# Filler transposes on the tensor engine around the phase boundary and the first pipelined turns

A Trainium2 kernel in raw Bass, reviewed for correctness before it was run.

## The reference

~~~python
import numpy as np
import jax
import jax.numpy as jnp
def _softmax(x, axis=-1):
    return jax.nn.softmax(x, axis=axis)
def _gelu(x):
    return jax.nn.gelu(x, approximate=True)
def _silu(x):
    return jax.nn.silu(x)
def _sigmoid(x):
    return jax.nn.sigmoid(x)
def _layernorm(x, axis=-1, eps=1e-05):
    m = jnp.mean(x, axis=axis, keepdims=True)
    v = jnp.var(x, axis=axis, keepdims=True)
    return (x - m) / jnp.sqrt(v + eps)
def _scatter_add(tgt, idx, src, axis=0):
    return tgt.at[idx].add(src)
def _segment_sum(src, seg, n):
    return jax.ops.segment_sum(src, seg, n)
kernel_name = 'mk_gps_d1_gnn_r8_305a37'
def setup_inputs(seed: int=0):
    np.random.seed(seed)
    _w = jnp.asarray
    def _rec_inputs():
        import jax
        import jax.numpy as jnp
        _gk = jax.random.key(seed)
        x = -0.0003713 + 1 * jax.random.normal(jax.random.fold_in(_gk, 1), (12500, 256), jnp.float32)
        src = jax.random.randint(jax.random.fold_in(_gk, 2), (200000,), 0, 12500, jnp.int32)
        dst = jnp.minimum((12500 * jax.random.uniform(jax.random.fold_in(_gk, 3), (200000,)) ** 2.0).astype(jnp.int32), 99999)
        _o = jnp.argsort(dst, stable=True)
        src = src[_o]
        dst = dst[_o]
        return (x, src, dst)
    x, src, dst = _rec_inputs()
    def _L0_gnn_setup():
        import jax, jax.numpy as jnp
        import numpy as np
        N, IN_CH, HEADS, OUT_CH, E = (6250, 256, 4, 64, 100000)
        key = jax.random.key(seed)
        k1, k2, k3, k4, k5 = jax.random.split(key, 5)
        x = jax.random.normal(k1, (N, IN_CH), dtype=jnp.float32)
        edge_index = jax.random.randint(k2, (2, E), 0, N, dtype=jnp.int64)
        bw = float(np.sqrt(6.0 / (IN_CH + HEADS * OUT_CH)))
        ba = float(np.sqrt(6.0 / (HEADS + OUT_CH)))
        weight = jax.random.uniform(k3, (IN_CH, HEADS * OUT_CH), jnp.float32, -bw, bw)
        attn_l = jax.random.uniform(k4, (HEADS, OUT_CH), jnp.float32, -ba, ba)
        attn_r = jax.random.uniform(k5, (HEADS, OUT_CH), jnp.float32, -ba, ba)
        return {'x': x, 'edge_index': edge_index, 'weight': weight, 'attn_l': attn_l, 'attn_r': attn_r}
    _L0_gnn_all = _L0_gnn_setup()
    _L0_gnn_in = {k: v for k, v in _L0_gnn_all.items() if k in ('weight', 'attn_l', 'attn_r')}
    del _L0_gnn_all
    def _L0_mix_setup():
        import jax, jax.numpy as jnp
        import numpy as np
        NHEAD = 8
        ATT_EPS = 1e-06
        LN_EPS = 1e-05
        def _layernorm(x, g, b):
            mu = jnp.mean(x, axis=-1, keepdims=True)
            var = jnp.mean(jnp.square(x - mu), axis=-1, keepdims=True)
            return (x - mu) * jax.lax.rsqrt(var + LN_EPS) * g + b
        key = jax.random.key(seed)
        ks = jax.random.split(key, 7)
        N, L, C = (4, 2048, 256)
        s = 1.0 / np.sqrt(C)
        return {'x': jax.random.normal(ks[0], (N, L, C), jnp.float32), 'Wq': jax.random.normal(ks[1], (C, C), jnp.float32) * s, 'Wk': jax.random.normal(ks[2], (C, C), jnp.float32) * s, 'Wv': jax.random.normal(ks[3], (C, C), jnp.float32) * s, 'Wm': jax.random.normal(ks[4], (C, C), jnp.float32) * s, 'W1': jax.random.normal(ks[5], (2 * C, 2 * C), jnp.float32) * (1.0 / np.sqrt(2 * C)), 'W2': jax.random.normal(ks[6], (2 * C, C), jnp.float32) * (1.0 / np.sqrt(2 * C)), 'g1': jnp.ones((C,), jnp.float32), 'b1': jnp.zeros((C,), jnp.float32), 'g2': jnp.ones((C,), jnp.float32), 'b2': jnp.zeros((C,), jnp.float32)}
    _L0_mix_all = _L0_mix_setup()
    _L0_mix_in = {k: v for k, v in _L0_mix_all.items() if k in ('Wq', 'Wk', 'Wv', 'Wm', 'W1', 'W2', 'g1', 'b1', 'g2', 'b2')}
    del _L0_mix_all
    def _L0_ffn_setup():
        import jax, jax.numpy as jnp
        import numpy as np
        B, A = (512, 8)
        IN, OUT = (256, 256)
        SH1, SH2 = (256, 128)
        EH1, EH2 = (128, 64)
        E, TOPK = (4, 2)
        def _shared_mlp(x, W1, b1, W2, b2, W3, b3):
            h = jax.nn.relu(x @ W1 + b1)
            h = jax.nn.relu(h @ W2 + b2)
            return h @ W3 + b3
        def _experts_mlp(x, eW1, eb1, eW2, eb2, eW3, eb3):
            h = jax.nn.relu(jnp.einsum('baf,efh->ebah', x, eW1) + eb1[:, None, None, :])
            h = jax.nn.relu(jnp.einsum('ebah,ehg->ebag', h, eW2) + eb2[:, None, None, :])
            o = jnp.einsum('ebag,ego->ebao', h, eW3) + eb3[:, None, None, :]
            return jnp.moveaxis(o, 0, -1)
        key = jax.random.key(seed)
        ks = jax.random.split(key, 16)
        s = 0.05
        return {'x': jax.random.normal(ks[0], (B, A, IN), jnp.float32), 'sW1': jax.random.normal(ks[1], (IN, SH1), jnp.float32) * s, 'sb1': jnp.zeros((SH1,), jnp.float32), 'sW2': jax.random.normal(ks[2], (SH1, SH2), jnp.float32) * s, 'sb2': jnp.zeros((SH2,), jnp.float32), 'sW3': jax.random.normal(ks[3], (SH2, OUT), jnp.float32) * s, 'sb3': jnp.zeros((OUT,), jnp.float32), 'eW1': jax.random.normal(ks[4], (E, IN, EH1), jnp.float32) * s, 'eb1': jnp.zeros((E, EH1), jnp.float32), 'eW2': jax.random.normal(ks[5], (E, EH1, EH2), jnp.float32) * s, 'eb2': jnp.zeros((E, EH2), jnp.float32), 'eW3': jax.random.normal(ks[6], (E, EH2, OUT), jnp.float32) * s, 'eb3': jnp.zeros((E, OUT), jnp.float32), 'gW': jax.random.normal(ks[7], (IN, E), jnp.float32) * s, 'gb': jnp.zeros((E,), jnp.float32)}
    _L0_ffn_all = _L0_ffn_setup()
    _L0_ffn_in = {k: v for k, v in _L0_ffn_all.items() if k in ('sW1', 'sb1', 'sW2', 'sb2', 'sW3', 'sb3', 'eW1', 'eb1', 'eW2', 'eb2', 'eW3', 'eb3', 'gW', 'gb')}
    del _L0_ffn_all
    return {'x': x, 'src': src, 'dst': dst, 'L0_gnn_weight': _L0_gnn_in['weight'], 'L0_gnn_attn_l': _L0_gnn_in['attn_l'], 'L0_gnn_attn_r': _L0_gnn_in['attn_r'], 'L0_mix_Wq': _L0_mix_in['Wq'], 'L0_mix_Wk': _L0_mix_in['Wk'], 'L0_mix_Wv': _L0_mix_in['Wv'], 'L0_mix_Wm': _L0_mix_in['Wm'], 'L0_mix_W1': _L0_mix_in['W1'], 'L0_mix_W2': _L0_mix_in['W2'], 'L0_mix_g1': _L0_mix_in['g1'], 'L0_mix_b1': _L0_mix_in['b1'], 'L0_mix_g2': _L0_mix_in['g2'], 'L0_mix_b2': _L0_mix_in['b2'], 'L0_ffn_sW1': _L0_ffn_in['sW1'], 'L0_ffn_sb1': _L0_ffn_in['sb1'], 'L0_ffn_sW2': _L0_ffn_in['sW2'], 'L0_ffn_sb2': _L0_ffn_in['sb2'], 'L0_ffn_sW3': _L0_ffn_in['sW3'], 'L0_ffn_sb3': _L0_ffn_in['sb3'], 'L0_ffn_eW1': _L0_ffn_in['eW1'], 'L0_ffn_eb1': _L0_ffn_in['eb1'], 'L0_ffn_eW2': _L0_ffn_in['eW2'], 'L0_ffn_eb2': _L0_ffn_in['eb2'], 'L0_ffn_eW3': _L0_ffn_in['eW3'], 'L0_ffn_eb3': _L0_ffn_in['eb3'], 'L0_ffn_gW': _L0_ffn_in['gW'], 'L0_ffn_gb': _L0_ffn_in['gb']}
def reference(x, src, dst, L0_gnn_weight, L0_gnn_attn_l, L0_gnn_attn_r, L0_mix_Wq, L0_mix_Wk, L0_mix_Wv, L0_mix_Wm, L0_mix_W1, L0_mix_W2, L0_mix_g1, L0_mix_b1, L0_mix_g2, L0_mix_b2, L0_ffn_sW1, L0_ffn_sb1, L0_ffn_sW2, L0_ffn_sb2, L0_ffn_sW3, L0_ffn_sb3, L0_ffn_eW1, L0_ffn_eb1, L0_ffn_eW2, L0_ffn_eb2, L0_ffn_eW3, L0_ffn_eb3, L0_ffn_gW, L0_ffn_gb):
    import jax
    import jax.numpy as jnp
    def _L0_gnn_ref(x, edge_index, weight, attn_l, attn_r):
        import jax, jax.numpy as jnp
        import numpy as np
        N, IN_CH, HEADS, OUT_CH, E = (6250, 256, 4, 64, 100000)
        heads, out_ch = attn_l.shape
        n = x.shape[0]
        xt = jnp.matmul(x, weight).reshape(-1, heads, out_ch)
        row, col = (edge_index[0], edge_index[1])
        alpha_l = jnp.einsum('ehd,hd->eh', xt[row], attn_l)
        alpha_r = jnp.einsum('ehd,hd->eh', xt[col], attn_r)
        alpha = jax.nn.softmax(jax.nn.leaky_relu(alpha_l + alpha_r, 0.01), axis=1)
        tmp = jnp.einsum('nh,nhd->nd', alpha[:n], xt[col[:n]])
        out = jnp.broadcast_to(tmp[:, None, :], (n, heads, out_ch))
        return out.reshape(n, heads * out_ch)
    def _L0_mix_ref(x, Wq, Wk, Wv, Wm, W1, W2, g1, b1, g2, b2):
        import jax, jax.numpy as jnp
        import numpy as np
        NHEAD = 8
        ATT_EPS = 1e-06
        LN_EPS = 1e-05
        def _layernorm(x, g, b):
            mu = jnp.mean(x, axis=-1, keepdims=True)
            var = jnp.mean(jnp.square(x - mu), axis=-1, keepdims=True)
            return (x - mu) * jax.lax.rsqrt(var + LN_EPS) * g + b
        N, L, C = x.shape
        H = NHEAD
        D = C // H
        q = (x @ Wq).reshape(N, L, H, D)
        k = (x @ Wk).reshape(N, L, H, D)
        v = (x @ Wv).reshape(N, L, H, D)
        Q = jax.nn.elu(q) + 1.0
        K = jax.nn.elu(k) + 1.0
        v = v / L
        KV = jnp.einsum('nshd,nshv->nhdv', K, v)
        Z = 1.0 / (jnp.einsum('nlhd,nhd->nlh', Q, K.sum(axis=1)) + ATT_EPS)
        msg = jnp.einsum('nlhd,nhdv,nlh->nlhv', Q, KV, Z) * L
        msg = msg.reshape(N, L, C) @ Wm
        msg = _layernorm(msg, g1, b1)
        h = jnp.concatenate([x, msg], axis=-1) @ W1
        h = jax.nn.relu(h) @ W2
        msg = _layernorm(h, g2, b2)
        return x + msg
    def _L0_ffn_ref(x, sW1, sb1, sW2, sb2, sW3, sb3, eW1, eb1, eW2, eb2, eW3, eb3, gW, gb):
        import jax, jax.numpy as jnp
        import numpy as np
        B, A = (512, 8)
        IN, OUT = (256, 256)
        SH1, SH2 = (256, 128)
        EH1, EH2 = (128, 64)
        E, TOPK = (4, 2)
        def _shared_mlp(x, W1, b1, W2, b2, W3, b3):
            h = jax.nn.relu(x @ W1 + b1)
            h = jax.nn.relu(h @ W2 + b2)
            return h @ W3 + b3
        def _experts_mlp(x, eW1, eb1, eW2, eb2, eW3, eb3):
            h = jax.nn.relu(jnp.einsum('baf,efh->ebah', x, eW1) + eb1[:, None, None, :])
            h = jax.nn.relu(jnp.einsum('ebah,ehg->ebag', h, eW2) + eb2[:, None, None, :])
            o = jnp.einsum('ebag,ego->ebao', h, eW3) + eb3[:, None, None, :]
            return jnp.moveaxis(o, 0, -1)
        all_out = _experts_mlp(x, eW1, eb1, eW2, eb2, eW3, eb3)
        shared = _shared_mlp(x, sW1, sb1, sW2, sb2, sW3, sb3)
        gates = jax.nn.softmax(x @ gW + gb, axis=-1)
        topv, topi = jax.lax.top_k(gates, TOPK)
        topw = jax.nn.softmax(topv, axis=-1)
        sel = jnp.take_along_axis(all_out, topi[:, :, None, :], axis=-1)
        gated = jnp.sum(sel * topw[:, :, None, :], axis=-1)
        return shared + gated
    edge_index = jnp.stack([src, dst])
    xn = _layernorm(x, axis=-1)
    x = x + _L0_gnn_ref(xn, edge_index, L0_gnn_weight, L0_gnn_attn_l, L0_gnn_attn_r) + _L0_mix_ref(xn[None], L0_mix_Wq, L0_mix_Wk, L0_mix_Wv, L0_mix_Wm, L0_mix_W1, L0_mix_W2, L0_mix_g1, L0_mix_b1, L0_mix_g2, L0_mix_b2)[0]
    x = x + _L0_ffn_ref(_layernorm(x, axis=-1)[None], L0_ffn_sW1, L0_ffn_sb1, L0_ffn_sW2, L0_ffn_sb2, L0_ffn_sW3, L0_ffn_sb3, L0_ffn_eW1, L0_ffn_eb1, L0_ffn_eW2, L0_ffn_eb2, L0_ffn_eW3, L0_ffn_eb3, L0_ffn_gW, L0_ffn_gb)[0]
    return x
_drawn_inputs = setup_inputs
def setup_inputs(seed=0):
    import zlib
    import numpy as np
    out = dict(_drawn_inputs(seed))
    spreads = {'L0_mix_g1': (1.0, 0.2),
     'L0_mix_b1': (0.0, 0.1),
     'L0_mix_g2': (1.0, 0.2),
     'L0_mix_b2': (0.0, 0.1),
     'L0_ffn_sb1': (0.0, 0.8),
     'L0_ffn_sb2': (0.0, 0.445),
     'L0_ffn_sb3': (0.0, 0.1),
     'L0_ffn_eb1': (0.0, 0.8),
     'L0_ffn_eb2': (0.0, 0.8),
     'L0_ffn_eb3': (0.0, 0.286),
     'L0_ffn_gb': (0.0, 0.8)}
    factors = {'L0_ffn_eW1': 3.066, 'L0_ffn_eW2': 2.679}
    for name, (base, spread) in spreads.items():
        noise = np.random.default_rng([zlib.crc32(name.encode()), seed]).standard_normal(out[name].shape)
        drawn = base * np.exp(spread * noise) if base else spread * noise
        out[name] = jnp.asarray(drawn.astype(out[name].dtype))
    for name, factor in factors.items():
        out[name] = (out[name] * factor).astype(out[name].dtype)
    return out
~~~

## The kernel before

This version passed the check below.

Parts that the change does not touch are left out, as marked.

~~~python
import math
from contextlib import ExitStack
import concourse.bass as bass
from concourse import mybir
F32 = mybir.dt.float32
F32R = mybir.dt.float32r
I32 = mybir.dt.int32
ALU = mybir.AluOpType
ACT = mybir.ActivationFunctionType
AXX = mybir.AxisListType.X
N_NODES = 12500
C = 256
HEADS, HEAD_CH = 4, 64
MIX_HEADS, MIX_CH = 8, 32
EXPERTS, TOPK = 4, 2
LN_EPS, ATT_EPS = 1e-5, 1e-6
P = 128
R = 128
T = 4
GR = R * T
NG = -(-N_NODES // GR)
LAST_T = 2
LAST_R = (N_NODES - (NG - 1) * GR) // LAST_T
LAST_AT = (NG - 1) * GR
CK = C // P
BANK = 512
LINE, HALF_LINE = 64, 32
MOVING, HELD = 0, 1
XT_W = C + HEADS
XA_W = XT_W + HEADS
KX_W = C + 2
XA_PITCH = KX_PITCH = 288
QUAD = 32
PARTS = (0, 8, 16)
# ... lines 35 to 37 left out
W_AT, W_TOTAL = {}, 0
# ... lines 39 to 42 left out
SEMAPHORES = (
# ... lines 44 to 53 left out
FIRST_LOADS, LATER_LOADS = 3, 27
def gps_layer(nc, A):
    ctx = ExitStack()
    with ctx:
        used = [0]
        def sb(name, shape, dt=F32, stack=ctx, side=None):
            lines = -(-4 * math.prod(shape[1:]) // LINE)
            if side is not None and used[0] % 2 != side:
                stack.enter_context(nc.sbuf_tensor(name + "_side", [P, LINE // 4], F32))
                used[0] += 1
            made = stack.enter_context(nc.sbuf_tensor(name, shape, dt))
            if -(-4 * math.prod(shape[1:]) // HALF_LINE) % 2:
                stack.enter_context(nc.sbuf_tensor(name + "_fill", [P, HALF_LINE // 4], F32))
            used[0] += lines
            return made
        S = {name: ctx.enter_context(nc.semaphore("s_" + name)) for name in SEMAPHORES}
        def tiles(g):
            return LAST_T if isinstance(g, int) and g == NG - 1 else T
        def nodes(g):
            return LAST_R if isinstance(g, int) and g == NG - 1 else R
        def pair_of(pair, t):
            return (2 * pair, 2 * pair + 1) if t == T else (pair,)
        def xn_done(groups):
            return T * (NG - 1) + LAST_T if isinstance(groups, int) and groups == NG else T * groups
        def due(count):
            return not isinstance(count, int) or count > 0
        table_xt = nc.dram_tensor("table_xt", [N_NODES, XT_W], F32)
        table_al = nc.dram_tensor("table_al", [N_NODES, HEADS], F32)
# ... lines 82 to 87 left out
        xT_hi_rows = nc.dram_tensor("xT_hi_table", [NG, P, CK * GR], F32).ap()
        xT_lo_rows = nc.dram_tensor("xT_lo_table", [NG, P, CK * GR], F32).ap()
        rn_rows = nc.dram_tensor("rn_table", [NG, R, 2 * T], F32).ap()
# ... lines 91 to 93 left out
        src_rows, dst_rows = [
            (A[name][0:LAST_AT].rearrange("(g p j) -> g p j", p=R, j=T),
             A[name][LAST_AT:N_NODES].rearrange("(p j) -> p j", j=LAST_T)) for name in ("src", "dst")]
        ident = sb("ident", [P, P])
        w_hi = sb("w_hi", [P, W_TOTAL], F32R, side=MOVING)
        w_lo = sb("w_lo", [P, W_TOTAL], F32R, side=MOVING)
# ... lines 100 to 125 left out
        LX, LM, LY, LZ = (0, 4), 1, 2, 3
# ... lines 127 to 209 left out
        psum = ctx.enter_context(nc.psum_tensor("psum", [P, 8, BANK], F32))
# ... lines 211 to 218 left out
        def wslice(t, name, chunk, lo=0, n=None):
            at, cols = W_AT[name]
            at += chunk * cols + lo
            return t[:, at:at + (cols if n is None else n)]
        def split_mm(pe, out, w, x, first, last):
            (wh, wl), (xh, xl) = w, x
# ... lines 225 to 237 left out
        def in_two(dma, out, in_, sem, rows=R):
            at = (rows - 1) // 16 * 16
            dma.dma_start(out[0:at], in_[0:at]).then_inc(S[sem], 16)
            dma.dma_start(out[at:rows], in_[at:rows]).then_inc(S[sem], 16)
        def load_idx(sp, v, par):
            n, t = nodes(v), tiles(v)
            for k, of in enumerate((src_rows, dst_rows)):
                sp.dma_start(idx[par][0:n, k, 0:t], group_of(of, v)).then_inc(S[f"idx{par}"], 16)
        def wr(name, chunks):
            at, cols = W_AT[name]
            return w_raw[:, at:at + chunks * cols].rearrange("p (c n) -> p c n", c=chunks)
        def rows_of(name):
            return A[name].rearrange("(c p) n -> p c n", p=P)
# ... lines 251 to 260 left out
        def _(sp):
# ... lines 262 to 287 left out
            def load_weights(v):
# ... lines 289 to 324 left out
                elif v in (15, 16, 17):
                    at = PARTS[v - 15]
                    load(ob_raw[at:at + EXPERTS, :], A["L0_ffn_eb3"])
                    load(ob_raw[at + EXPERTS:at + EXPERTS + 1, :], A["L0_ffn_sb3"].rearrange("(o n) -> o n", o=1))
            def phase1(v, par):
                if not isinstance(v, int) or v + 3 < NG:
                    sp.wait_ge(S["xn1"], xn_done(v + 2))
                    load_x(v + 3, 1 - par, "x")
                elif v + 2 <= NG:
                    sp.wait_ge(S["xn1"], xn_done(v + 2))
                    load_x((v + 3) % 2, (v + 3) % 2, "y")
                    load_idx(sp, (v + 3) % 2, (v + 3) % 2)
                if isinstance(v, int) and v == NG - 3:
                    sp.wait_ge(S["xo0"], 4 * dma16(NG - 3, 0))
                    load_xT(0, 0)
                    load_rn(0, 0)
                if isinstance(v, int) and v == NG - 2:
                    sp.wait_ge(S["xo1"], 4 * dma16(NG - 2, 1))
                    load_rn(1, 1)
# ... lines 344 to 349 left out
            for v in range(NG):
                phase1(v, v % 2)
                load_weights(v)
            sp.wait_ge(S["tab0"], 64 * ((NG + 1) // 2))
# ... lines 354 to 360 left out
            sp.dma_start(gb_bc[:], A["L0_ffn_gb"].partition_broadcast(R)).then_inc(S["gw"], 16)
            def phase2(i, par, a=True, c=True, more=True, next_xT=True):
                if next_xT:
                    sp.wait_ge(S["xT_free"], i)
                    load_xT(i + 1, 1 - par)
                if a and more:
                    sp.wait_ge(S[f"gath{par}"], 8 * dma16(i, par))
                    load_idx(sp, i + 2, par)
                if c:
                    if due(i - 1):
                        sp.wait_ge(S["out"], i - 1)
                    in_two(sp, out_rows[0][i - 2], flat(xmid[par]), f"st{par}")
                if a and more:
                    sp.wait_ge(S["t"], i + 1)
                    load_x(i + 2, par, "y")
                    load_rn(i + 2, par)
            sp.wait_ge(S["gath0"], 8 * dma16(0, 0))
            load_idx(sp, 2, 0)
            sp.wait_ge(S["xT_free"], 1)
            load_xT(2, 0)
            sp.wait_ge(S["gath1"], 8 * dma16(1, 1))
            load_idx(sp, 3, 1)
            for i in range(2):
                sp.wait_ge(S["t"], i + 1)
                load_x(i + 2, i, "y")
                load_rn(i + 2, i)
            steps(sp, phase2, 2, NG - 4)
            for i in range(NG - 4, NG - 2):
                phase2(i, i % 2)
            for i in range(NG - 2, NG + 1):
                phase2(i, i % 2, a=i < NG, more=False, next_xT=i + 1 < NG)
            for pair in range(2):
                cols = slice(pair * C, (pair + 1) * C)
                sp.wait_ge(S["t_out"], pair + 1)
                in_two(sp, out_rows[1][:, cols], flat(xmid[0])[:, cols], "st0", LAST_R)
            sp.wait_ge(S["st0"], 32 * ((NG + 1) // 2) + 32)
            sp.wait_ge(S["st1"], 32 * (NG // 2))
        @block.tensor
        def _(pe):
            def transposes(src, b, done, norm=None, before=0, t=T):
                for j in range(t):
                    if norm is not None:
                        pe.wait_ge(S[norm], before + j + 1)
                    for c in range(CK):
                        last = pe.transpose(psum[:, b + c, j * R:(j + 1) * R], src[:, j, c * P:(c + 1) * P],
                                            ident[0:R, 0:R])
                last.then_inc(S[done], 1)
            def tile(t, c, j):
                return t[:, c, j * R:(j + 1) * R]
            def p1_transpose(v, par):
                if due(v):
                    pe.wait_ge(S["x1T"], v)
                transposes(xn1[par], 0, "x1t", "xn1", T * v, tiles(v))
            def p1_k(v, par):
                pe.wait_ge(S["x1T"], v + 1)
                if due(v):
                    pe.wait_ge(S["kf"], v)
                t = tiles(v)
                for j in range(t):
                    for c in range(CK):
                        last = split_mm(pe, rowt(2, j, t), (tile(x1T_hi[par], c, j), tile(x1T_lo[par], c, j)),
                                        (wk_hi[:, c, :], wk_lo[:, c, :]), c == 0, c == CK - 1)
                last.then_inc(S["k_mm"], 1)
            def p1_table(v, par, pair):
                if due(2 * v + pair):
                    pe.wait_ge(S["xts"], 2 * v + pair)
                for j in pair_of(pair, tiles(v)):
                    for c in range(CK):
                        last = split_mm(pe, psum[0:R, 4 + j % 2, 0:XA_W],
                                        (tile(x1T_hi[par], c, j), tile(x1T_lo[par], c, j)),
                                        (wx_hi[:, c, 0:XA_W], wx_lo[:, c, 0:XA_W]), c == 0, c == CK - 1)
                last.then_inc(S["xt_mm"], 1)
            def p1_kx(v, par, pair, first=False, last=False):
                if pair == 0:
                    pe.wait_ge(S["k_split"], v + 1)
                    pe.wait_ge(S["x_split"], v + 1)
                n, t = nodes(v), tiles(v)
                for j in pair_of(pair, t):
                    for q in range(CK):
                        part = slice(q * P, (q + 1) * P)
                        end = split_mm(pe, psum[:, 6 + q, 0:KX_W], (k_hi[par][0:n, j, part], k_lo[par][0:n, j, part]),
                                       (xr_hi[par][0:n, j, 0:KX_W], xr_lo[par][0:n, j, 0:KX_W]),
                                       first and j == 0, last and j == t - 1)
                if pair == 1:
                    end.then_inc(S["kx"], 1)
            def phase1(v, par, kx=True, more=True):
                p1_k(v, par)
                if more:
                    p1_transpose(v + 1, 1 - par)
                for pair in range(2):
                    p1_table(v, par, pair)
                    if kx:
                        p1_kx(v - 1, 1 - par, pair, first=isinstance(v, int) and v == 1)
            def hidden(name, chunk, o, b, x, n=CK, t=T):
                for c in range(n):
# ... lines 456 to 458 left out
                return last
            def p2_q(i, par, bank=6):
                pe.wait_ge(S[f"xl{par}"], 2 * dma16(i, par))
                for q in range(CK):
                    last = hidden("Wq", 0, q, bank + q, (xT_hi[par], xT_lo[par]), t=tiles(i))
                last.then_inc(S["q_mm"], 1)
            def p2_den(i, bank=6):
                pe.wait_ge(S["q"], i + 1)
                for q in range(CK):
                    for j in range(tiles(i)):
                        last = pe.matmul(psum[j * QUAD:(j + 1) * QUAD, bank, 0:R], kden[:, q, :], tile(qf, q, j),
                                         start=q == 0, stop=q == CK - 1)
                last.then_inc(S["den"], 1)
            def p2_expand(i, bank=6):
                pe.wait_ge(S["den_rows"], i + 1)
                for q in range(CK):
                    pe.matmul(colT(bank + q, t=tiles(i)), den_sel[:, q, :], rdenT[:, 0:tiles(i) * R], start=True,
                              stop=True).then_inc(S["dx"], 1)
            def p2_m(i):
# ... lines 478 to 485 left out
            def w1_part(half, o, b, x, t=T):
                for c in range(CK):
                    k = 2 * half + c
                    last = split_mm(pe, colT(b, t=t),
                                    (wslice(w_hi, "W1", k, o * P, P), wslice(w_lo, "W1", k, o * P, P)),
                                    (x[0][:, c, 0:t * R], x[1][:, c, 0:t * R]), k == 0, k == 3)
                return last
            def first_k(half):
                for j in (2 * half, 2 * half + 1):
                    for c in range(CK):
                        last = split_mm(pe, rowt(2, j), (tile(x1T_hi[0], c, j), tile(x1T_lo[0], c, j)),
                                        (wk_hi[:, c, :], wk_lo[:, c, :]), c == 0, c == CK - 1)
                return last
            pe.wait_ge(S["ident"], 1)
            for half, done in enumerate(("x1t_first", "x1t")):
                for j in range(2):
                    pe.wait_ge(S["xn1"], 2 * half + j + 1)
                    for c in range(CK):
                        last = pe.transpose(psum[:, 4 * half + c, j * R:(j + 1) * R],
                                            xn1[0][:, 2 * half + j, c * P:(c + 1) * P], ident[0:R, 0:R])
                last.then_inc(S[done], 1)
            pe.wait_ge(S["wk_split"], 1)
            pe.wait_ge(S["x1T_first"], 1)
            first_k(0)
            pe.wait_ge(S["x1T"], 1)
            first_k(1).then_inc(S["k_mm"], 1)
            p1_transpose(1, 1)
            pe.wait_ge(S["w_split1"], 1)
            for pair in range(2):
                p1_table(0, 0, pair)
            phase1(1, 1)
            steps(pe, phase1, 2, NG - 2)
            phase1(NG - 2, (NG - 2) % 2)
            phase1(NG - 1, (NG - 1) % 2, more=False)
            pe.wait_ge(S["w_later"], 16 * LATER_LOADS)
            for o in range(4):
                for c in range(CK):
                    last = pe.matmul(psum[:, 0, o:o + 1], wslice(w_raw, "W1", 2 + c, o * P, P), b1_col[:, c:c + 1],
                                     start=c == 0, stop=c == CK - 1)
            last.then_inc(S["hb_mm"], 1)
            pe.wait_ge(S["w_lo"], 1)
            pe.wait_ge(S["kf"], NG)
            p2_q(0, 0, 2)
            for pair in range(2):
                p1_kx(NG - 1, (NG - 1) % 2, pair, last=True)
            pe.wait_ge(S["kxs"], 1)
            pe.wait_ge(S["xts"], 2 * NG)
            for c in range(CK):
                for q in range(CK):
                    last = pe.transpose(psum[:, 4 + c, q * P:(q + 1) * P], kx[:, q, c * P:(c + 1) * P], ident[:])
            last.then_inc(S["kxt_mm"], 1)
            pe.wait_ge(S["kden"], 1)
            p2_den(0)
            pe.wait_ge(S["kxT"], 1)
            for q in range(CK):
                for c in range(CK):
                    last = pe.matmul(psum[:, 1, q * P:(q + 1) * P], wv[:, c, q * P:(q + 1) * P],
                                     kxT[:, c, q * P:(q + 1) * P], start=c == 0, stop=c == CK - 1)
            last.then_inc(S["kv_mm"], 1)
            w1_part(0, 0, 4, (xT_hi[0], xT_lo[0]))
            p2_expand(0)
            pe.wait_ge(S["kvT"], 1)
            for q in range(CK):
                last = pe.matmul(psum[:, 5, q * C:(q + 1) * C], kvT[:, q, :], wm[:, q, :], start=True, stop=True)
            last.then_inc(S["p1_pe"], 1)
            def w2_pair(i, pair):
                if pair == 0:
                    pe.wait_ge(S["s1_relu"], 2 * (i - 1))
                else:
                    pe.wait_ge(S["e1_relu"], 4 * (i - 1))
                for j in (2 * pair, 2 * pair + 1):
                    for k in range(4):
                        last = split_mm(pe, rowt(0, j), (tile(h_hi, k, j), tile(h_lo, k, j)),
                                        (wslice(w_hi, "W2", k), wslice(w_lo, "W2", k)), k == 0, k == 3)
                last.then_inc(S["w2"], 1)
            def p2_logits(i, t=T, bank=1):
                pe.wait_ge(S["zf"], i - 1)
                for c in range(CK):
                    for j in range(t):
                        last = pe.matmul(psum[j * QUAD:(j + 1) * QUAD, bank, 0:R], gate_w[:, c, :], tile(zf, c, j),
                                         start=c == 0, stop=c == CK - 1)
                last.then_inc(S["lg_mm"], 1)
            def second_experts(i, q, t=T):
                pe.wait_ge(S["e1_relu"], 4 * (i - 2) + 2 * q + 2)
                for m in range(2):
                    e = 2 * q + m
                    last = pe.matmul(psum[m * HEAD_CH:(m + 1) * HEAD_CH, 2 + q, 0:t * R], second_w[:, e, :],
                                     e1[:, e, 0:t * R], start=True, stop=True)
                last.then_inc(S["e2_mm"], 1)
            def phase2(i, par, second=False):
                xT, mT, zT = (xT_hi[par], xT_lo[par]), (mT_hi, mT_lo), (z_hi, z_lo)
                xT_old = (xT_hi[1 - par], xT_lo[1 - par])
                if not second:
                    pe.wait_ge(S["y"], i - 1)
                transposes(row_n, MT2_BANK if second else 0, "mt", "m_norm", T * (i - 1))
                w1_part(0, 2, 6, xT_old)
                w1_part(0, 3, 7, xT_old).then_inc(S["xT_free"], 1)
                if second:
                    pe.wait_ge(S["mT"], i)
                else:
                    pe.wait_ge(S["out"], i - 2)
                p2_q(i, par, Q_BANK)
                pe.wait_ge(S["mT"], i)
                ahead = 3 if second else 2
                for o in range(ahead):
                    w1_part(1, o, 4 + o, mT).then_inc(S["h_mm"], 1)
                transposes(row_z, 0, "zt", "z_norm", T * (i - 2))
                for o in range(ahead, 4):
                    w1_part(1, o, 4 + o, mT).then_inc(S["h_mm"], 1)
                if second:
                    p2_den(i, Q_BANK)
                pe.wait_ge(S["zT"], i - 1)
                pe.wait_ge(S["h_relu"], 4 * (i - 1) + 2)
                hidden("sW1", 0, 0, 5, zT).then_inc(S["s1_mm"], 1)
                p2_logits(i)
                if not second:
                    p2_den(i, Q_BANK)
                hidden("sW1", 0, 1, 0, zT).then_inc(S["s1_mm"], 1)
                pe.wait_ge(S["h_relu"], 4 * (i - 1) + 4)
                for e in range(EXPERTS):
                    if e == 1:
                        pe.wait_ge(S["s1_relu"], 2 * (i - 2) + 1)
                        pe.wait_ge(S["lg"], i - 1)
                        pe.transpose(psum[0:R, 5, 0:P], logitsT[:], ident[:]).then_inc(S["lt_mm"], 1)
                    hidden("eW1", 2 * e, 0, E1_BANKS[e], zT).then_inc(S["e1_mm"], 1)
                pe.wait_ge(S["h_lo"], 2 * i)
                for pair in range(2):
                    w2_pair(i, pair)
                pe.wait_ge(S["gate_rows"], i - 1)
                pe.transpose(psum[:, 5, 0:R], flat(scale_rows), ident[0:R, 0:R]).then_inc(S["scale_t"], 1)
                p2_expand(i)
                pe.wait_ge(S["s1_lo"], i - 1)
                hidden("sW2", 0, 0, 4, (s1_hi, s1_lo)).then_inc(S["s2_mm"], 1)
                for q in range(2):
                    second_experts(i, q)
                pe.wait_ge(S["scaleT"], i - 1)
                pe.wait_ge(S["s2_out"], i - 1)
                for q in range(2):
                    last = pe.matmul(colT(4 + q), gate_sel[:, q, :], scaleT[:], start=True, stop=True)
                last.then_inc(S["gb"], 1)
                p2_m(i)
                pe.wait_ge(S["e2g"], 2 * (i - 1))
                w1_part(0, 0, 4, xT, tiles(i))
                w1_part(0, 1, 5, xT, tiles(i))
                pe.wait_ge(S["s2_lo"], i - 1)
                pe.wait_ge(S["e2_relu"], 2 * (i - 1))
                for j in range(T):
                    out = rowt(2, j)
                    pe.matmul(out, scaleT[:, j * R:(j + 1) * R], out_bias[:], start=True, stop=False)
                    split_mm(pe, out, (s2_hi[:, j * R:(j + 1) * R], s2_lo[:, j * R:(j + 1) * R]),
                             (wslice(w_hi, "sW3", 0), wslice(w_lo, "sW3", 0)), False, False)
                    if j == 0:
                        pe.wait_ge(S["e2_lo"], i - 1)
                    for q in range(2):
                        last = split_mm(pe, out, (tile(h_hi, q, j), tile(h_lo, q, j)),
                                        (wslice(w_hi, "eW3", q), wslice(w_lo, "eW3", q)), False, q == 1)
                last.then_inc(S["out_mm"], 1)
            def expert(e, bank, t=T):
                hidden("eW1", 2 * e, 0, bank, (z_hi, z_lo), t=t).then_inc(S["e1_mm"], 1)
            def logits_and_s1(i, t=T):
                pe.wait_ge(S["zT"], i - 1)
# ... lines 647 to 649 left out
            def turn_logits(i):
                pe.wait_ge(S["lg"], i - 1)
                pe.wait_ge(S["s1_relu"], 2 * (i - 2) + 1)
                pe.transpose(psum[0:R, 5, 0:P], logitsT[:], ident[:]).then_inc(S["lt_mm"], 1)
            def turn_gates(i):
                pe.wait_ge(S["gate_rows"], i - 1)
                pe.transpose(psum[:, 5, 0:R], flat(scale_rows), ident[0:R, 0:R]).then_inc(S["scale_t"], 1)
            def second_shared(bank, t=T):
                hidden("sW2", 0, 0, bank, (s1_hi, s1_lo), t=t).then_inc(S["s2_mm"], 1)
            def spread_gates(i, t=T):
                pe.wait_ge(S["scaleT"], i - 1)
# ... lines 661 to 720 left out
            def end_turn():
                i, t = NG + 1, LAST_T
                pe.wait_ge(S["lg"], i - 1)
                pe.transpose(psum[0:R, END_LOGITS, END_LOGITS_AT:END_LOGITS_AT + P], logitsT[:],
                             ident[:]).then_inc(S["lt_mm"], 1)
                pe.wait_ge(S["zT"], i - 1)
                for o in range(2):
                    hidden("sW1", 0, o, 5 - 5 * o, (z_hi, z_lo), t=t).then_inc(S["s1_mm"], 1)
                for e in range(EXPERTS):
                    if e == 1:
                        pe.wait_ge(S["s1_relu"], 2 * (i - 2) + 1)
                    if e == 2:
                        pe.wait_ge(S["out"], i - 2)
                    expert(e, END_E1[e], t)
                pe.wait_ge(S["t_s1"], 1)
                second_shared(S2_BANK, t)
                for q in range(2):
                    if q == 1:
                        turn_gates(i)
                    second_experts(i, q, t)
                spread_gates(i, t)
                out_shared(i, END_OUT, 2, t)
                for q, done in enumerate(("t_e2", "e2_lo")):
                    pe.wait_ge(S[done], 1 if q == 0 else i - 1)
                    for j in range(t):
                        last = split_mm(pe, psum[0:R, END_OUT[j], 0:C], (tile(h_hi, q, j), tile(h_lo, q, j)),
                                        (wslice(w_hi, "eW3", q), wslice(w_lo, "eW3", q)), False, q == 1)
                        if q == 1:
                            last.then_inc(S["out_mm"], 1)
            def turn0():
                p2_q(1, 1, 2)
                pe.wait_ge(S["g_split"], 1)
                p2_m(0)
                w1_part(0, 1, 5, (xT_hi[0], xT_lo[0]))
            def turn1():
                xT0, xT1, mT = (xT_hi[0], xT_lo[0]), (xT_hi[1], xT_lo[1]), (mT_hi, mT_lo)
                p2_den(1, 2)
                transposes(row_n, 0, "mt", "m_norm", 0)
                w1_part(0, 2, 6, xT0)
                w1_part(0, 3, 7, xT0).then_inc(S["xT_free"], 1)
                pe.wait_ge(S["mT"], 1)
                for o in range(2):
                    w1_part(1, o, 4 + o, mT).then_inc(S["h_mm"], 1)
                p2_expand(1, 2)
                for o in range(2, 4):
                    w1_part(1, o, 4 + o, mT).then_inc(S["h_mm"], 1)
                pe.wait_ge(S["h_relu"], 2)
                w1_part(0, 0, 4, xT1)
                w1_part(0, 1, 5, xT1)
                pe.wait_ge(S["h_relu"], 4)
                p2_m(1)
                pe.wait_ge(S["h_lo"], 2)
                for pair in range(2):
                    for j in (2 * pair, 2 * pair + 1):
                        for k in range(4):
                            last = split_mm(pe, rowt(0, j), (tile(h_hi, k, j), tile(h_lo, k, j)),
                                            (wslice(w_hi, "W2", k), wslice(w_lo, "W2", k)), k == 0, k == 3)
                    last.then_inc(S["w2"], 1)
            turn0()
            turn1()
            phase2(2, 0, second=True)
            steps(pe, phase2, 3, NG - 1)
            phase2(NG - 1, (NG - 1) % 2)
            last_turn()
            end_turn()
        @block.scalar
        def _(act):
            def normalize(out, src, which, done, t=T):
                for j in range(t):
                    act.activation(out[:, j, :], src(j), ACT.Identity, bias=nm[which][:, j:j + 1],
                                   scale=rs[which][:, j:j + 1]).then_inc(S[done], 1)
# ... lines 792 to 798 left out
            def p1_copyT(v, par):
# ... lines 800 to 805 left out
                act.activation(x1T_hi[par][:, :, 0:t * R], colT(0, 2, t), ACT.Copy).then_inc(S["x1T_hi"], 1)
            def phase1(v, par, more=2):
                act.wait_ge(S["k_mm"], v + 1)
                if due(v - 1):
                    act.wait_ge(S["k_split"], v - 1)
                t = tiles(v)
                act.activation(kf[par][:, 0:t, :], rows4(2, t), ACT.Exp).then_inc(S["k_exp"], 1)
                if more >= 1:
                    p1_copyT(v + 1, 1 - par)
                for pair in range(2):
# ... lines 816 to 822 left out
                    act.activation(xts[par][:, to, :], psum[0:R, of, 0:XT_W], ACT.Copy).then_inc(S["xts"], 1)
                if more >= 2:
                    p1_norm(v + 2, par)
            p1_norm(0, 0)
# ... lines 827 to 830 left out
            p1_norm(1, 1)
            phase1(0, 0)
            phase1(1, 1)
            steps(act, phase1, 2, NG - 3)
            act.wait_ge(S["w_later"], 16 * LATER_LOADS)
            for v in range(NG - 3, NG):
                phase1(v, v % 2, more=NG - 1 - v)
                if v == NG - 2:
                    act.wait_ge(S["w2_mean"], 1)
# ... lines 840 to 864 left out
            def copy_scales(i, t=T):
# ... lines 866 to 869 left out
                last.then_inc(S["scaleT"], 1)
            def expert(i, e, bank, t=T):
                act.wait_ge(S["e1_mm"], 4 * (i - 2) + e + 1)
                act.activation(e1[:, e, 0:t * R], colT(bank, t=t), ACT.Relu,
                               bias=e1_bias[:, e:e + 1]).then_inc(S["e1_relu"], 1)
            def soft_exp(i, a, c):
                act.wait_ge(S["soft_sub"], i + 1)
                part = slice(0 if c else 1, 2 if a else 1)
                act.activation(soft_e[:, part, :, :], soft[:, part, :, :], ACT.Exp).then_inc(S["soft_exp"], 1)
            def phase2(i, par, second=False):
                act.wait_ge(S["mt"], i)
                act.activation(mT_hi[:], colT(MT2_BANK if second else 0, 2), ACT.Copy).then_inc(S["mT_hi"], 1)
                def first_relu(o):
                    relu_split(relu[0][:, o, :], h_hi[:, o, :], 4 + o, h_bias[:, o:o + 1], 4 * (i - 1) + o + 1,
# ... lines 884 to 889 left out
                def z_high():
                    act.wait_ge(S["zt"], i - 1)
                    act.activation(z_hi[:], colT(0, 2), ACT.Copy).then_inc(S["z_hi"], 1)
                if second:
                    act.wait_ge(S["h_lo"], 1)
                    first_relu(0)
# ... lines 896 to 943 left out
            def top_exp(i):
                act.wait_ge(S["gates"], i - 1)
                act.activation(top_e[:], soft_e[:, 0, :, :], ACT.Exp).then_inc(S["top_exp"], 1)
            def second_shared(i, bank=S2_BANK, t=T):
                act.wait_ge(S["s2_mm"], i - 1)
                n = t * R
                act.activation(relu[2][:, 0, 0:n], colT(bank, t=t), ACT.Relu,
                               bias=s2_bias[:, 0:1]).then_inc(S["s2_out"], 1)
                act.drain()
# ... lines 953 to 1042 left out
            turn1()
            phase2(2, 0, second=True)
            steps(act, phase2, 3, NG - 1)
            phase2(NG - 1, (NG - 1) % 2)
# ... lines 1047 to 1049 left out
        def _(dve):
# ... lines 1051 to 1067 left out
            def p1_lowT(v, par):
# ... lines 1069 to 1071 left out
                tt(x1T_lo[par][:, :, now], colT(0, 2, t), x1T_hi[par][:, :, now], ALU.subtract).then_inc(S["x1T"], 1)
            def phase1(v, par, more=2):
                if due(v - 1):
                    dve.wait_ge(S["kx"], v - 1)
                t = tiles(v)
                dve.wait_ge(S["xn1"], xn_done(v + 1))
                if isinstance(v, int) and v < 2:
                    dve.wait_ge(S["xr_ones"], 1)
                dve.tensor_copy(xr_hi[par][:, 0:t, 0:C], xn1[par][:, 0:t, :]).then_inc(S["xr_hi"], 1)
                if more >= 2:
                    p1_stats(v + 2, par)
                dve.wait_ge(S["k_exp"], v + 1)
# ... lines 1084 to 1086 left out
                stt(k, rows4(2, t), 1.0, k, ALU.add, ALU.max).then_inc(S["kf"], 1)
                if more >= 1:
                    p1_lowT(v + 1, 1 - par)
                dve.drain()
# ... lines 1091 to 1151 left out
            def second_parts(n):
# ... lines 1153 to 1155 left out
                if n == 1:
                    for k in range(4):
                        stt(wslice(w_lo, "W2", k), wslice(w_raw, "W2", k), w2_nmean[:, k:k + 1],
                            wslice(w_hi, "W2", k), ALU.add, ALU.subtract)
            def feature_low(i, bank=6):
                dve.wait_ge(S["q_mm"], i + 1)
                if due(2 * i):
                    dve.wait_ge(S["qz_hi"], 2 * i)
                t = tiles(i)
                ts(qf[:, :, 0:t * R], colT(bank, 2, t), 0.0, None, ALU.min).then_inc(S["q_min"], 1)
            def feature_high(i, bank=6):
                dve.wait_ge(S["q_exp"], i + 1)
                t = tiles(i)
                now = qf[:, :, 0:t * R]
                stt(now, colT(bank, 2, t), 0.0, now, ALU.max, ALU.add).then_inc(S["q"], 1)
            for v in range(NG - 3, NG):
                phase1(v, v % 2, more=NG - 1 - v)
# ... lines 1173 to 1193 left out
            dve.tensor_copy(h_bias[:], psum[:, 0, 0:4])
            def soft_chain_in(i, par, a, c, bank=5, at=0):
                if a:
                    dve.wait_ge(S[f"gath{par}"], 8 * dma16(i, par))
# ... lines 1198 to 1236 left out
            def top_weights(i):
# ... lines 1238 to 1254 left out
                at = PARTS[1]
                tt(scale_rows[:, :, at:at + EXPERTS], top_e[:], top_hi[:], ALU.subtract).then_inc(S["gate_rows"], 1)
            def one_over_den(i, bank=6):
                dve.wait_ge(S["den"], i + 1)
                t = tiles(i)
# ... lines 1260 to 1285 left out
            def graph_layer(v, par):
# ... lines 1287 to 1289 left out
                for h in range(HEADS):
# ... lines 1291 to 1299 left out
                    dve.drain()
            def phase2(i, par, a=True, b=True, c=True, more=True, second=False):
                if b:
                    residual(i - 1, 1 - par, (0,))
# ... lines 1304 to 1460 left out
            def end_turn():
# ... lines 1462 to 1484 left out
                for j in range(t):
                    at = xmid[par][:, j, :]
                    dve.wait_ge(S["out_mm"], i - 2 + j + 1)
                    tt(at, at, psum[0:R, END_OUT[j], 0:C], ALU.add).then_inc(S["t_out"], 1)
            def over_den(i, bank):
                for q in range(CK):
                    dve.wait_ge(S["dx"], 2 * i + q + 1)
                    tt(qf[:, q, :], qf[:, q, :], colT(bank + q), ALU.mult).then_inc(S["q_den"], 1)
            def query_low(i):
                for q in range(CK):
# ... lines 1495 to 1565 left out
        def _(pool):
# ... lines 1567 to 1582 left out
            pool.affine_select(out=ident[:], in_=ident[:], compare_op=ALU.not_equal, fill=1.0, base=0,
                               pattern=[[-1, P]], channel_multiplier=1).then_inc(S["ident"], 1)
            rstd(LX[0], "mv_x1", 1, "rs_x1", plus_one=rn1[0][:, 0, :])
            pool.memset(gate_w[:], 0.0)
# ... lines 1587 to 1593 left out
            def p1_rstd(v, par):
# ... lines 1595 to 1598 left out
                rstd(LX[par], "mv_x1", v + 1, "rs_x1", plus_one=rn1[par][:, 0, :])
            def phase1(v, par, more=True):
                pool.wait_ge(S["xr_hi"], v + 1)
                if due(v - 1):
# ... lines 1603 to 1630 left out
            def low(out, src, hi, done):
                ptt(out, src, hi, ALU.subtract).then_inc(S[done], 1)
            def phase2(i, par, a=True, b=True, c=True, more=True):
                ahead = a and more and b
                if a:
# ... lines 1636 to 1697 left out
_INS = ["x", "src", "dst", "L0_gnn_weight", "L0_gnn_attn_l", "L0_gnn_attn_r", "L0_mix_Wq", "L0_mix_Wk", "L0_mix_Wv",
# ... lines 1699 to 1701 left out
def kernel(**inputs):
# ... lines 1703 to 1707 left out
    for name in _INS:
        a = np.ascontiguousarray(inputs[name])
        arrays[f"in_{name}"] = a
        aps[name] = nc.dram_tensor(f"in_{name}", a.shape, mybir.dt.from_np(a.dtype), kind="ExternalInput").ap()
    aps["out"] = nc.dram_tensor("out_0", (N_NODES, C), F32, kind="ExternalOutput").ap()
# ... lines 1713 to 1716 left out
~~~

## The change

The tensor engine idles while other engines finish the last phase-1 group, the KV products and the first phase-2 turns, so its clock gate falls back to half rate. A helper `keep_clock(n, bank, at)` issues `n` identity transposes into PSUM space that holds nothing needed, placed just before the waits where those gaps occur. The last phase-1 turn is written out so that filler can sit inside it, and the turn `second=True` gets filler before each pair of W2 products. Results and semaphore counts are meant to stay the same.

~~~diff
--- before.py
+++ after.py
@@ -404,8 +404,11 @@
                     for c in range(CK):
                         last = pe.transpose(psum[:, b + c, j * R:(j + 1) * R], src[:, j, c * P:(c + 1) * P],
                                             ident[0:R, 0:R])
                 last.then_inc(S[done], 1)
+            def keep_clock(n, bank, at=0):
+                for _ in range(n):
+                    pe.transpose(psum[:, bank, at:at + P], ident[:], ident[:])
             def tile(t, c, j):
                 return t[:, c, j * R:(j + 1) * R]
             def p1_transpose(v, par):
                 if due(v):
@@ -515,9 +518,14 @@
                 p1_table(0, 0, pair)
             phase1(1, 1)
             steps(pe, phase1, 2, NG - 2)
             phase1(NG - 2, (NG - 2) % 2)
-            phase1(NG - 1, (NG - 1) % 2, more=False)
+            p1_k(NG - 1, (NG - 1) % 2)
+            for pair in range(2):
+                p1_table(NG - 1, (NG - 1) % 2, pair)
+                if pair == 0:
+                    keep_clock(9, 1)
+                p1_kx(NG - 2, NG % 2, pair)
             pe.wait_ge(S["w_later"], 16 * LATER_LOADS)
             for o in range(4):
                 for c in range(CK):
                     last = pe.matmul(psum[:, 0, o:o + 1], wslice(w_raw, "W1", 2 + c, o * P, P), b1_col[:, c:c + 1],
@@ -527,14 +535,16 @@
             pe.wait_ge(S["kf"], NG)
             p2_q(0, 0, 2)
             for pair in range(2):
                 p1_kx(NG - 1, (NG - 1) % 2, pair, last=True)
+            keep_clock(14, 1)
             pe.wait_ge(S["kxs"], 1)
             pe.wait_ge(S["xts"], 2 * NG)
             for c in range(CK):
                 for q in range(CK):
                     last = pe.transpose(psum[:, 4 + c, q * P:(q + 1) * P], kx[:, q, c * P:(c + 1) * P], ident[:])
             last.then_inc(S["kxt_mm"], 1)
+            keep_clock(7, 1)
             pe.wait_ge(S["kden"], 1)
             p2_den(0)
             pe.wait_ge(S["kxT"], 1)
             for q in range(CK):
@@ -542,8 +552,9 @@
                     last = pe.matmul(psum[:, 1, q * P:(q + 1) * P], wv[:, c, q * P:(q + 1) * P],
                                      kxT[:, c, q * P:(q + 1) * P], start=c == 0, stop=c == CK - 1)
             last.then_inc(S["kv_mm"], 1)
             w1_part(0, 0, 4, (xT_hi[0], xT_lo[0]))
+            keep_clock(6, 5)
             p2_expand(0)
             pe.wait_ge(S["kvT"], 1)
             for q in range(CK):
                 last = pe.matmul(psum[:, 5, q * C:(q + 1) * C], kvT[:, q, :], wm[:, q, :], start=True, stop=True)
@@ -607,10 +618,14 @@
                         pe.wait_ge(S["s1_relu"], 2 * (i - 2) + 1)
                         pe.wait_ge(S["lg"], i - 1)
                         pe.transpose(psum[0:R, 5, 0:P], logitsT[:], ident[:]).then_inc(S["lt_mm"], 1)
                     hidden("eW1", 2 * e, 0, E1_BANKS[e], zT).then_inc(S["e1_mm"], 1)
+                if second:
+                    keep_clock(9, 5, 2 * P)
                 pe.wait_ge(S["h_lo"], 2 * i)
                 for pair in range(2):
+                    if second and pair == 1:
+                        keep_clock(24, 5, 2 * P)
                     w2_pair(i, pair)
                 pe.wait_ge(S["gate_rows"], i - 1)
                 pe.transpose(psum[:, 5, 0:R], flat(scale_rows), ident[0:R, 0:R]).then_inc(S["scale_t"], 1)
                 p2_expand(i)
@@ -753,9 +768,11 @@
                 p2_m(0)
                 w1_part(0, 1, 5, (xT_hi[0], xT_lo[0]))
             def turn1():
                 xT0, xT1, mT = (xT_hi[0], xT_lo[0]), (xT_hi[1], xT_lo[1]), (mT_hi, mT_lo)
+                keep_clock(8, 1)
                 p2_den(1, 2)
+                keep_clock(6, 1)
                 transposes(row_n, 0, "mt", "m_norm", 0)
                 w1_part(0, 2, 6, xT0)
                 w1_part(0, 3, 7, xT0).then_inc(S["xT_free"], 1)
                 pe.wait_ge(S["mT"], 1)
~~~

## The check

The check is the build for the chip, then a run in the instruction-level simulator with its race detector on. The run must end, and the outputs must be finite and agree with the reference within bounds. The ways it can end:

A. it passes
B. a data race: two accesses to the same memory (SBUF, PSUM or DRAM) that nothing orders, a PSUM bank conflict among them
C. a semaphore race: a wait that different increments can meet, or an increment or clear that is not ordered with a wait and can change what the wait sees
D. deadlock or hang: instructions wait on each other for ever, whether the build finds the cycle, the simulator stops, or the run times out
E. NaN or inf turns up in an output or on the way
F. wrong values: finite, but they differ from the reference by more than the check allows
G. a read of memory that was never written or still holds another tile's data, or an access out of bounds
H. the build refuses the kernel: no space, an operand or instruction that the hardware rules do not allow, or a check of the builder such as low-precision accumulation
I. the chip stops the program with an error

## The review, before the run

**Unrolled last phase-1 turn.** NG = ceil(12500/512) = 25. The old call had par = 0, so its kx used parity 1, and `NG % 2` is 1. `first` was false because v is 24. The order of `p1_k`, `p1_table` and `p1_kx` is unchanged, and so are all increments. Safe.

**Semaphores.** `keep_clock` neither waits nor increments, so no count moves and no cycle can appear.

**Operands.** `ident` is an fp32 [128,128] tile. The tensor engine has waited on `ident` since its start. The output is 128 fp32 columns inside one bank: 0:128, or 256:384 with `at=2*P`. Legal.

**Accumulation bits.** A filler write could disturb an open group in the same bank.
- The kx groups stay open in banks 6 and 7, and filler uses only banks 1 and 5.
- `w1_part(0, 0, 4, ...)` is open in bank 4 when `keep_clock(6, 5)` runs. `w1_part(0, 1, 5, ...)` opens bank 5 later, in `turn0`.
- In the second turn, `w1_part(0, 1, 5, xT, ...)` also follows the filler.

Safe.

**`keep_clock(9, 1)`, `(14, 1)`, `(7, 1)`.** Bank 1 last held the transposes of group 24. `p1_k(24)` waits `x1T >= 25`, which the vector engine raises after its subtraction, and that follows the scalar copy. No transpose for group 25 is issued. The h_bias copy reads bank 0. The next use of bank 1 is `kv_mm`, on the same in-order engine. Safe.

**`keep_clock(6, 5)`.** Bank 5 held the kx transposes. The wait on `kxT` comes before the KV products, and those need both chunks copied out. The next writer is the `kvT @ wm` matmul on the same engine. Safe.

**`turn1`, bank 1.** The KV product there was consumed before `pe.wait_ge(S["kvT"], 1)` passed. `p2_m` is in omitted lines. It very likely uses banks 6 and 7, because `transposes(row_n, 0, ...)` already overwrites banks 0 and 1 tile by tile on `m_norm`. Safe.

**`phase2(2, 0, second=True)`, bank 5.** This place deserves the least trust.

At e == 1 the tensor engine runs `pe.transpose(psum[0:R, 5, 0:P], logitsT[:], ident[:]).then_inc(S["lt_mm"], 1)`. The softmax chain, `soft_chain_in(..., bank=5, at=0)` on the vector engine, takes those logits from bank 5, columns 0:128, after `lt_mm`. The first signal back that proves this read finished is `gate_rows`, as far as the visible code shows, waited for just before `scale_rows` is transposed into bank 5.

Both filler runs come before that wait. Between the `lt_mm` increment and `keep_clock(9, 5, 2 * P)` there are only the `hidden` products for experts 1 to 3, and no visible wait. `keep_clock(24, 5, 2 * P)` adds only `h_lo >= 4` and, through `w2_pair(2, 0)`, `s1_relu >= 2`. Neither is shown to follow the logits read.

The offset 256:384 keeps the logits bytes intact, so values would survive. The bank is still shared: the filler writes all 128 partitions of bank 5 while the vector engine may read 128 partitions of it. The Trainium skill's PSUM page states that two engines on the same bank and 32-partition quadrant collide even at disjoint columns, and that the hardware does not arbitrate. The base code appears to respect this. The first group's two halves go to banks `4 * half + c` rather than to neighbouring columns, and `p2_expand` signals one bank at a time.

The 18 or so matmuls before the first filler run may usually give the read time to finish. Time is not an order, and the 33 filler transposes cover much of the wait in which the softmax chain runs.

**Numerics.** Filler results are never read, and every later use of these regions starts a fresh group or a transpose.

Chances: A 0.22, B 0.72, C 0.01, D 0.01, E 0.005, F 0.015, G 0.01, H 0.005, I 0.005.

Forecast: B

## The result

The version failed with a data race.

~~~text
PsumBankConflict: PSUM bank conflict (core 0): DVE READ(psum) and the earlier PE WRITE(psum) both use PSUM bank 5, partitions 0-31, and nothing orders them: the earlier instruction is PE instruction #2362 and engine DVE is only synchronized with PE instructions through #2335. Two engines may not access one 2048-byte PSUM bank within the same 32-partition quadrant at the same time, reads included and whether or not their bytes overlap (here partitions 0-127 on PE and 0-127 on DVE): the bank is one single-ported RAM per partition and the hardware does not arbitrate. On trn2 the NEFF runs to completion and NRT reports TRAINIUM_NC_ERROR_TYPE_PSUM_COLLISION (NRT_EXEC_COMPLETED_WITH_ERR, code 1004), a colliding read can return corrupted data and a colliding Activation or DVE write is mostly dropped; measured for every pairing of a PE write, an Activation read or write and a DVE read or write in one block, clean across quadrants and across banks. Order the two with a semaphore wait, or put them on different banks. (neuron-cc's scheduler fences such pairs, in a pass concourse does not run; Tile serializes the accesses to each PSUM bank.)
Prior Instruction I-1713 :  PE Matmult out=[dt.float32@psum_set+2816:[[4096, 128], [1, 128]]] in=[dt.float32@ident_set:[[128, 128], [1, 128]], dt.float32@ident_set:[[128, 128], [1, 128]]] start_tensor_calc=True stop_tensor_calc=True is_transpose=True tile_size=(128, 128) tile_position=(0, 0) 
Current Instruction I-4674 : DVE TensorTensor wait:S[s_lt_mm]>=1 out=[dt.float32@soft_set:[[32, 128], [1, 16]]] in=[dt.float32@psum_set+2560:[[4096, 128], [32, 4], [1, 4]], dt.float32@gb_bc_set:[[4, 128], [0, 4], [1, 4]]] op=AluOpType.add 
~~~

## The repair

A later version passed the same check. Against the failing version:

~~~diff
--- before.py
+++ after.py
@@ -614,23 +614,23 @@
                 hidden("sW1", 0, 1, 0, zT).then_inc(S["s1_mm"], 1)
                 pe.wait_ge(S["h_relu"], 4 * (i - 1) + 4)
                 for e in range(EXPERTS):
                     if e == 1:
                         pe.wait_ge(S["s1_relu"], 2 * (i - 2) + 1)
                         pe.wait_ge(S["lg"], i - 1)
                         pe.transpose(psum[0:R, 5, 0:P], logitsT[:], ident[:]).then_inc(S["lt_mm"], 1)
                     hidden("eW1", 2 * e, 0, E1_BANKS[e], zT).then_inc(S["e1_mm"], 1)
                 if second:
-                    keep_clock(9, 5, 2 * P)
+                    keep_clock(9, 3)
                 pe.wait_ge(S["h_lo"], 2 * i)
                 for pair in range(2):
                     if second and pair == 1:
-                        keep_clock(24, 5, 2 * P)
+                        keep_clock(24, 3)
                     w2_pair(i, pair)
                 pe.wait_ge(S["gate_rows"], i - 1)
                 pe.transpose(psum[:, 5, 0:R], flat(scale_rows), ident[0:R, 0:R]).then_inc(S["scale_t"], 1)
                 p2_expand(i)
                 pe.wait_ge(S["s1_lo"], i - 1)
                 hidden("sW2", 0, 0, 4, (s1_hi, s1_lo)).then_inc(S["s2_mm"], 1)
                 for q in range(2):
                     second_experts(i, q)
                 pe.wait_ge(S["scaleT"], i - 1)
~~~

## Which parts matter

Each of these was run through the same check:

- only the part of the repair at lines 623 to 623 (from `keep_clock(9, 5, 2 * P)`) of the failing version: failed with a data race ("PsumBankConflict: PSUM bank conflict (core 0): PE WRITE(psum) and the earlier DVE READ(psum) both use PSUM bank 5, partitions 0-31, and nothing orders them: the earlier instruction is DVE instruction #506 and engine PE is only synchronized with DVE instructions through #495. Two engines may not access one 2048-byte PSUM bank within the same 32-partition quadrant at the same time, reads included and whether or not their bytes overlap (here partitions 0-127 on DVE and 0-127 on PE): the bank is one single-ported RAM per partition and the hardware does not a")
- only the part of the repair at lines 627 to 627 (from `keep_clock(24, 5, 2 * P)`) of the failing version: failed with a data race, as before

## Why

**The fault.** Two added lines in `phase2` write PSUM bank 5 while the vector engine may still be reading it: `keep_clock(9, 5, 2 * P)` and `keep_clock(24, 5, 2 * P)`. Each filler transpose writes `psum[:, bank, at:at + P]`, which is all 128 partitions of bank 5, columns 256 to 383.

**Who else uses the bank.** At `e == 1` the tensor engine runs `pe.transpose(psum[0:R, 5, 0:P], logitsT[:], ident[:]).then_inc(S["lt_mm"], 1)`. The vector engine then reads the logits from bank 5 in the softmax chain. The tool prints that read as a TensorTensor add with `wait:S[s_lt_mm]>=1`.

The addresses fit. With 512 columns per bank, `psum_set+2560` is bank 5 column 0, and `psum_set+2816` is bank 5 column 256. No earlier visible code increments `lt_mm`, so a wait for 1 belongs to `phase2(2, 0, second=True)`.

**What is not ordered.** The `lt_mm` wait orders the read after the logits transpose, but not against anything the tensor engine issues later. The message says the vector engine is synchronized with PE only through #2335 and names PE #2362, 27 instructions on. If `split_mm`, whose body is left out, issues three matmuls, then `hidden` for experts 1 to 3 gives 3 × 2 × 3 = 18. The nine fillers make 27, so #2362 would be the ninth filler of the first run.

In the other direction, the tensor engine has no wait covering the read until the one for `e1_relu` in `w2_pair(i, 1)`, after both filler runs, followed by `pe.wait_ge(S["gate_rows"], i - 1)`. That wait stands before the next visible original write to bank 5 and after both filler runs.

The offset `2 * P` keeps the bytes apart. The rule is per bank and 32-partition quadrant, so separate columns do not help.

**The repair.** Both lines move to bank 3, as `keep_clock(9, 3)` and `keep_clock(24, 3)`. The part runs show that each is needed.
- With only line 623 changed, the conflict turns round: a PE write against an earlier DVE read, DVE #506, with PE synchronized through #495. The full repair differs only at line 627 and passes, so the second filler run causes this one. It also shows that `h_lo` and the wait inside `w2_pair(i, 0)` do not cover the read.
- With only line 627 changed, the first filler run still races.

This is a cure: the two engines no longer share the bank at that point. No visible code is shown to need what bank 3 holds there. The next visible write to it is `second_experts(i, q)` at `q == 1`, on the same engine, starting a fresh group. That earlier readers of bank 3 have finished, and that nothing omitted needs it, rests on the passing run, because `p2_m`, `Q_BANK`, `MT2_BANK` and `E1_BANKS` are left out.

**Not involved.** The fillers in bank 1, `keep_clock(6, 5)` before `p2_expand(0)`, and the written-out last phase-1 turn are all unchanged in the passing version.

**Not settled.** The check does not say whether the fillers keep the clock up. The Trainium skill's TensorE page says that transpose mode does not bring the gate to full rate as ordinary matmuls do. Keeping bank 5 and waiting for `gate_rows` before the fillers would order them after the read, but it would hold back the W2 products, and the omitted code does not show whether another engine waits for those products before `gate_rows` is raised, which would be a deadlock (not run).

## On a chip

Yes, it can do harm whenever the two accesses overlap in time: the Trainium skill's PSUM page reports that a PE write against a VectorE read in one bank and quadrant raises a collision error with status 1004, even at disjoint columns, and that the colliding reads mostly return wrong data. Here that could corrupt the gate logits. No run on a chip is shown, so how often the accesses would overlap is unknown.

## The review in hindsight

The forecast and the place were both right. The deciding step was asking which signal proves that the logits read has finished: "The first signal back that proves this read finished is `gate_rows`" (the wait for `e1_relu` in `w2_pair(i, 1)` in fact covers the read a little earlier, but it too comes after both filler runs). The review then saw that "Both filler runs come before that wait". It also refused to take the column offset as protection, applying the rule by bank and quadrant.

One remark leaned the wrong way. "The 18 or so matmuls before the first filler run may usually give the read time to finish" was a guess about timing. The tool names the filler as the earlier instruction and the read as the later one, so in that run the read had not come first. The review did not rest on the guess, since it added that time is not an order.

It looked at the waits before each of the two filler runs. The part runs confirm that each races separately, the second with the read as the earlier access.

## What to carry to other kernels

When adding dummy matmuls or transposes, treat each as a real PSUM write and find the wait that proves every other engine has finished with that bank. Free columns in the bank are not enough: the collision rule is per bank and 32-partition quadrant. A semaphore that lets the reader start does not hold back the writer's later instructions; look for the signal coming back. Check each inserted site separately, since moving only one of the two here still failed.
